# A change to a kernel

A Trainium2 kernel in raw Bass. Each change is traced through the code before it is run; then its result is given, and at the end why.

## The inputs

The reference program's inputs, by name, type and shape:

~~~text
x: float32 [100000, 16]
src: int32 [50000]
dst: int32 [50000]
edge_attr_2: float32 [50000, 2]
edge_attr_8: float32 [50000, 8]
edge_weight: float32 [50000]
node_vec1: float32 [100000, 1]
L0_gnn_weight: float32 [16]
L0_gnn_self_loop_weight: float32 []
L1_gnn_weight: float32 [4, 4, 16, 16]
L2_gnn_ln_g_n: float32 [16]
L2_gnn_ln_b_n: float32 [16]
L2_gnn_We_n: float32 [8, 128]
L2_gnn_be_n: float32 [128]
L2_gnn_Wr_n: float32 [16, 8]
L2_gnn_b_n: float32 [8]
L2_gnn_ln_g_r: float32 [16]
L2_gnn_ln_b_r: float32 [16]
L2_gnn_We_r: float32 [8, 128]
L2_gnn_be_r: float32 [128]
L2_gnn_Wr_r: float32 [16, 8]
L2_gnn_b_r: float32 [8]
L3_gnn_W_msg_tp: float32 [16, 8, 16]
L3_gnn_W_msg_lin: float32 [16, 16]
L3_gnn_W_upd_tp: float32 [16, 16, 16]
L3_gnn_W_upd_lin: float32 [16, 16]
~~~

## The kernel

This version passes the check below. Parts that the changes do not touch are left out, as marked.

~~~python
import concourse.bass as bass
from concourse import mybir
from contextlib import ExitStack
P = 128
N, E, D = 100000, 50000, 16
COLS = 784
NPAD = P * COLS
BC = 16
NB = COLS // BC
BW = BC * D
ROWS = 3
JB = 17
NBS = ROWS * JB
JW = JB * 28
CH = 112
NCH = COLS // CH
CW = CH * D
PER = CH // BC
FULL = N // COLS
LAST = N - FULL * COLS
WIDE = FULL // 16 * 16
ET = E // P
REST = E - ET * P
EC = 392
VS, GS = 14, 28
NAT = ET + 1
T = 440
G = 8
GROUPS = T // G
RING = 4
FD, FS = 21, 13
D_EW, D_SRC, D_LO, D_HI, D_REV, D_FWD = 0, 1, 2, 3, 4, 12
S_FWD, S_UV, S_DST, S_LO, S_HI = 0, 8, 10, 11, 12
T2 = 8
A9 = T2 + 1
HALF = 8
ZW = T
BLANKS = 20
EPS = 1e-5
class Steps:
    def __init__(self, eng, sem):
        self.eng, self.sem, self.k = eng, sem, 0
    def did(self, instruction):
        self.k += 1
        instruction.then_inc(self.sem, 1)
    def settle(self):
        self.eng.wait_ge(self.sem, self.k)
def build_gnn(nc, x_in, src_in, dst_in, attr2_in, attr8_in, attr8_rev_in, ew_in, w0_in, slw_in, w1_in,
# ... lines 49 to 52 left out
    ALU, ACT, AX = mybir.AluOpType, mybir.ActivationFunctionType, mybir.AxisListType
    NORM_MSG = float((D * T2) ** -0.5)
    NORM_UPD = float((D * D) ** -0.5)
    NORM_LIN = float(D ** -0.5)
    ctx = ExitStack()
    with ctx:
        def sb(name, shape, dt=f32):
            return ctx.enter_context(nc.sbuf_tensor(name, shape, dt))
        def sem(name):
            return ctx.enter_context(nc.semaphore(name))
        table = nc.dram_tensor("table", (NPAD, D), f32)
        rec_by = [nc.dram_tensor("edges_by_dst", (P * T, FD), f32),
                  nc.dram_tensor("edges_by_src", (P * T, FS), f32)]
        scan = [nc.dram_tensor(f"scan{s}", (P, T * BW), f32) for s in range(2)]
        scan_by_column = nc.dram_tensor("scan_by_column", (P, T * BW), f32)
# ... lines 68 to 93 left out
        shifts = [sb(f"shift{s}", [P, 1]) for s in range(2)]
        bias16 = sb("bias16", [P, D])
        w1raw = sb("w1raw", [P, 4 * D])
        w3raw = sb("w3raw", [P, P])
# ... lines 98 to 102 left out
        def stage(words, dt=f32):
            nonlocal at
            at += words
            ap = x[:, at - words:at]
            return ap.bitcast(dt) if dt != f32 else ap
# ... lines 108 to 111 left out
        OH = h[:, 0:NBS * EC // 2].bitcast(bf16).rearrange("p (j u) -> p j u", j=NBS)
        JG = NBS * GS
# ... lines 114 to 127 left out
        at_lo = [work[:, i * 1024:(i + 1) * 1024] for i in range(2)]
        spread = [work[:, 2048 + i * G * BW:2048 + (i + 1) * G * BW] for i in range(2)]
        tin = [work[:, 7168:7168 + CW], work[:, 0:CW]]
        sq = [work[:, (1 + i) * CW:(2 + i) * CW] for i in range(2)]
        nat_at = 0
        def late(words):
            nonlocal nat_at
            nat_at += words
            return natD[:, nat_at - words:nat_at]
# ... lines 137 to 156 left out
        def sums_at(c, j):
            if c % 2:
                return work[:, 2048 + j * BW:2048 + (j + 1) * BW]
            o = 2048 + j * BW if j < 4 else nat_at - (PER - j) * BW
            return natD[:, o:o + BW]
# ... lines 162 to 166 left out
        psK = ctx.enter_context(nc.psum_tensor("psK", [P, 2048], f32))
        psX = ctx.enter_context(nc.psum_tensor("psX", [P, 2048], f32))
        psT = psX[:, 0:512]
        psP = [psX[:, 512:1024], psX[:, 1024:1536]]
        psR = psX[:, 1536:2048]
        product_at = psP + [psK[:, 0:512], psK[:, 512:1024]]
        raw = [psR[:, 256 + i * P:256 + (i + 1) * P] for i in range(2)]
        psQ = [psX[:, 0:1024], psX[:, 1024:2048]]
        pre = [ps[:, :].rearrange("p (b c) -> p b c", c=512)[:, 0:ROWS, 0:JW] for ps in (psX, psK)]
# ... lines 176 to 178 left out
        CENTERED = [(psX[:, 0:1536], 0, 1536), (psK[:, 1792:2048], 1536, CW)]
# ... lines 180 to 200 left out
        w4_psum = sem("w4_psum")
        w4_ready = sem("w4_ready")
        stored = sem("stored")
        dve_step = sem("dve_step")
        names = ("taken", "outer", "bandT", "bandS", "prod", "used", "preact", "silu", "hats", "hatsraw",
                 "abs", "lo", "spread", "summed", "run")
        lacks = [("outer", "bandT", "bandS", "prod", "used", "preact", "silu", "hats", "hatsraw"),
                 ("taken", "preact", "silu"),
# ... lines 209 to 221 left out
        up = {n: sem(f"u_{n}") for n in unames}
        root_s = {n: sem(f"r_{n}") for n in ("rows", "rowsS", "seeded", "sums", "added")}
        def v3(ap, f=D):
            return ap.rearrange("p (u f) -> p u f", f=f)
        def node_rows(t):
            return t.ap().rearrange("(p c) f -> p (c f)", p=P)
        def slots(s):
            return rec_by[s].ap().rearrange("(p t) f -> p (t f)", p=P)
        def at_chunk(t, c):
            return t[:, c * CW:(c + 1) * CW]
        FIELDS = [FD, FS]
        ORDER = [0, 1, 0, 1]
        LO, HI, ROW = [D_LO, S_LO], [D_HI, S_HI], [D_SRC, S_DST]
        def field(l, k, f, n=1):
            F = FIELDS[ORDER[l]]
            return v3(rec[k][:, 0:G * F], F)[:, :, f:f + n]
        def turns(g, n):
            return g // n + 1
        def past(l, k, n):
            return l * ((GROUPS - k + n - 1) // n)
        def fetched(l, g):
            return 16 * (past(l, g % RING, RING) + turns(g, RING))
        def gathered(l, g):
            return 16 * G * (past(l, g % RING, RING) + turns(g, RING))
        def kept_runs(l, g):
            return 16 * (past(l, g % 2, 2) + turns(g, 2))
        MASKS = 12
        CLEARED = 12
        IDS = 16 * 4
        ATTRS = 16 * 8
        SMALL = 16 * 2
        WEIGHTS = 16 * (2 + 8 * 13)
        LATE = 16 * 9
        NATIVE = 16 * NAT
        def last_run(c):
            return max(GROUPS - 2, (T - 1 - (NB - PER * (c + 1))) // G)
        def landed_run(c):
            return (T - 1 - (NB - PER * (c + 1))) // G
        TWOS = COLS // 8 - GROUPS
        def root_block(g):
            return (2 * g, 2) if g < TWOS else (g + TWOS, 1)
        QUADS = CH // 4
        DEEP = 4
        LAG = DEEP - 1
        PARTS = [(0, 4), (4, 3), (7, 4), (11, 3)]
        def bank_S(c, j):
            return 8 * c + j
        def bank_U(c, j):
            return 8 * c + 4 + j
        def products(q):
            return (wide[q % DEEP].rearrange("p (u k i) -> p u k i", k=D, i=D),
                    halves[q % DEEP].rearrange("p (u k i) -> p u k i", k=D, i=D // 2))
        block = ctx.enter_context(nc.Block())
        @block.sync
        def _(sp):
            def load(o, i, signal):
                sp.dma_start(o, i).then_inc(signal, 16)
            sp.wait_ge(cleared, CLEARED)
            with nc.allow_non_contiguous_dma(reason="the last column of edges and small weights"):
# ... lines 281 to 288 left out
                def empty(s):
                    w = BLANKS * FIELDS[s]
                    sp.dma_start(slots(s).rearrange("p (k w) -> p k w", w=w),
                                 blank[s][:, None, :].to_broadcast([P, T // BLANKS, w]))\
                        .then_inc(zeroed[s], 16)
                sp.wait_ge(blanks, 4)
                empty(0)
                load(w0[:, :], w0_in[None, :].to_broadcast([P, D]), small_in)
                load(slw1[:, :], slw_in[None, :].to_broadcast([P, 1]), small_in)
                sp.wait_ge(unstaged, 1)
                sp.wait_ge(copied, 6)
# ... lines 300 to 303 left out
                sp.dma_start(x[FULL:FULL + 1, LAST * D:].rearrange("p (k w) -> p k w", k=D),
                             zeros[FULL:FULL + 1, None, 0:COLS - LAST].to_broadcast([1, D, COLS - LAST]))\
                    .then_inc(x_in_sem, 16)
                empty(1)
                load(bias16[:, 0:HALF], bias_n_in[None, :].to_broadcast([P, HALF]), weights)
                load(bias16[:, HALF:D], bias_r_in[None, :].to_broadcast([P, HALF]), weights)
                for v in range(8):
                    band = slice(D * v, D * v + D)
# ... lines 312 to 320 left out
                for l in range(4):
                    s, e = ORDER[l], ed[l]
                    F = FIELDS[s]
                    def fetch(g):
                        sp.dma_start(rec[g % RING][:, 0:G * F], slots(s)[:, g * (G * F):(g + 1) * (G * F)])\
                            .then_inc(rec_in[g % RING], 16)
                    def keep_run(g):
                        sp.wait_ge(e["run"], G * g + G)
                        to = scan_by_column if l == 3 else scan[l % 2]
                        sp.dma_start(to.ap()[:, g * (G * BW):(g + 1) * (G * BW)], accs[l][g % 2])\
                            .then_inc(run_out[g % 2], 16)
# ... lines 332 to 335 left out
                    if l == 0:
                        for v in range(8):
                            load(mlinT[0:D, D * v:D * v + D], Wmlin_in.rearrange("q h -> h q"), late_in)
                        load(v3(upd[0:D, :]), Wupd_in.rearrange("i h k -> h i k"), late_in)
                    for g in range(GROUPS - RING):
                        sp.wait_ge(e["spread"], g + 1)
                        sp.wait_ge(e["lo"], g + 1)
                        fetch(g + RING)
                        if g:
                            keep_run(g - 1)
                    def runs_out(g):
                        for q in (g - 1, g):
                            sp.wait_ge(run_out[q % 2], kept_runs(l, q))
                    def last_tiles(c):
                        return [sp.value_load(last[s][0:1, bass.ds(j + c * PER, 1)], min_val=0, max_val=T - 1)
                                for j in range(PER)]
                    def block_sums(c, tiles):
# ... lines 353 to 361 left out
                        for j, t in enumerate(tiles):
                            sp.dma_start(to[:, bass.ds(j * BW, BW)] if l < 3 else sums_at(c, j), whole.ap()[:, bass.ds(t * BW, BW)])\
                                .then_inc(signal, 16)
                    for g in range(GROUPS - RING - 1, GROUPS - 1):
                        keep_run(g)
                        if l and g == landed_run(0) + 2:
                            block_sums(0, last_tiles(0))
                    tiles = last_tiles(1 if l else 0)
                    sp.wait_ge(e["summed"], GROUPS * 2)
                    if l == 0:
                        sp.wait_ge(e["run"], GROUPS * G)
                    for c in range(NCH):
                        if l == 0 and c == 1:
                            keep_run(GROUPS - 1)
                        if l and c == 0:
                            continue
                        if l == 0 and c % 2:
                            continue
                        if c > 1:
                            tiles = last_tiles(c)
                        runs_out(last_run(c))
                        block_sums(c, tiles)
                        if l and c == 1:
                            keep_run(GROUPS - 1)
        @block.gpsimd
        def _(pool):
# ... lines 388 to 414 left out
            def place(s):
                F, nat = FIELDS[s], (natD, natS)[s]
                pool.wait_ge(zeroed[s], 16)
                pool.wait_ge(copied, 6)
                for v in range(VS):
                    pool.wait_ge(places[s], v + 1)
                    for u in range(v * GS, min(v * GS + GS, NAT)):
                        n = REST if u == ET else P
                        pool.indirect_dma_start(
                            out=rec_by[s].ap(), out_offset=bass.IndirectOffsetOnAxis(ap=pos[s][0:n, u:u + 1], axis=0),
                            in_=nat[0:n, u * F:(u + 1) * F], in_offset=None).then_inc(placed[s], 16)
            place(0)
            for l in range(4):
# ... lines 428 to 430 left out
                pool.wait_ge(nd[l]["store"], 16 * NCH)
                for g in range(GROUPS):
                    k = g % RING
                    pool.wait_ge(rec_in[k], fetched(l, g))
# ... lines 435 to 444 left out
            def finish(c):
                xs = x[:, bass.ds(c * CW, CW)]
                pool.wait_ge(up["emptied"], bank_U(c, 3) + 1)
                if c == 0:
                    pool.wait_ge(up["resid"], 1)
                nc.gpsimd.tensor_tensor(xs, xs, tC, ALU.add).then_inc(up["done"], 1)
            def update(c, first):
                for q in range(QUADS):
                    if q == 17 and not first:
                        finish(c - 1)
                    w, hf = products(q)
                    pool.wait_ge(up["used"], c * QUADS + (q + 1))
                    nc.gpsimd.tensor_tensor(hf, w[:, :, :, 0:8], w[:, :, :, 8:16], ALU.add).then_inc(up["half"], 1)
# ... lines 458 to 461 left out
        def _(pe):
# ... lines 463 to 484 left out
                def turn(c, tiles):
                    for b in tiles:
                        k = nc.tensor.transpose(psK[:, b * P:(b + 1) * P],
                                                h[:, c * CW + b * P:c * CW + (b + 1) * P], ident[:, :])
                        if b == 7 or b == 13:
                            k.then_inc(n["turned"], 1)
                def squares(c):
                    pe.wait_ge(n["square"], c + 1)
                    if c:
                        pe.wait_ge(n["varsum2"], c)
                    for b in range(CW // P):
                        k = nc.tensor.matmul(psV[:, b * 8:(b + 1) * 8], sq[0][:, b * P:(b + 1) * P],
                                             rowmask[:, :], start=True, stop=True)
                    k.then_inc(n["varsum"], 1)
# ... lines 499 to 517 left out
            for l in range(4):
# ... lines 519 to 528 left out
                def sums_of(q, tiles):
                    par = q % 2
                    for t in tiles:
                        o = t * BW
                        lo = at_lo[par][:, t * P:(t + 1) * P]
                        if l == 3:
                            for half in range(2):
                                k = nc.tensor.matmul(psK[:, o + half * P:o + (half + 1) * P],
                                                     spread[par][:, o + half * P:o + (half + 1) * P], lo,
                                                     start=True, stop=True)
                        else:
                            k = nc.tensor.matmul(psK[:, o:o + BW], lo, spread[par][:, o:o + BW], start=True, stop=True)
                        if t % 4 == 3:
                            k.then_inc(e["summed"], 1)
                def sums(q, half):
                    if half == 0:
                        pe.wait_ge(e["spread"], q + 1)
                        pe.wait_ge(e["lo"], q + 1)
                    if q:
                        pe.wait_ge(e["run"], q * G + (4 * half + 4 - G))
                    sums_of(q, range(4 * half, 4 * half + 4))
                def late_product(g, m):
                    s, row, high, w = parts[m]
                    if g == 1:
                        pe.wait_ge(e["used"], m + 1)
                    elif g > 1:
                        pe.wait_ge(e["run"], (g - 2) * G + 2 * (m - 1))
                    nc.tensor.matmul(psK[:, (m - 2) * 512:(m - 2) * 512 + w.shape[1]],
                                     featT[row:row + high, s * P:(s + 1) * P], w[row:row + high, :],
                                     start=True, stop=True).then_inc(e["prod"], 1)
                def upper_sums(g):
                    pe.wait_ge(e["spread"], g)
                    pe.wait_ge(e["lo"], g)
                    if g > 1:
                        pe.wait_ge(e["run"], (g - 1) * G)
                    sums_of(g - 1, range(4, 8))
                def lower_sums(g):
                    for b in range(2):
                        pe.wait_ge(e["used"], g * n + 3 + b)
                        sums_of(g - 1, (2 * b, 2 * b + 1))
                def product(g, m):
                    s, row, high, w = parts[m]
                    if g:
                        pe.wait_ge(e["used"], (g - 1) * n + (m + 1))
                    nc.tensor.matmul(psP[m % 2][:, 0:w.shape[1]], featT[row:row + high, s * P:(s + 1) * P],
                                     w[row:row + high, :],
                                     start=True, stop=True).then_inc(e["prod"], 1)
                def root_rows(g):
                    pe.wait_ge(root_s["rows"], g + 1)
                    for b in range(root_block(g)[1]):
                        nc.tensor.transpose(psT[:, 256 + b * P:256 + (b + 1) * P], rootH[:, b * P:(b + 1) * P],
                                            ident[:, :])
                def root_products(g):
                    pe.wait_ge(root_s["seeded"], g + 1)
                    pe.wait_ge(root_s["rowsS"], g + 1)
                    for b in range(root_block(g)[1]):
                        for s in range(2):
                            kk = nc.tensor.matmul(psR[:, b * P:(b + 1) * P],
                                                  rootT[:, (2 * s + b) * P:(2 * s + b + 1) * P],
                                                  Wroot[s], start=False, stop=s == 1, skip_group_check=True)
                    kk.then_inc(root_s["sums"], 1)
                def outer_products(g):
                    pe.wait_ge(e["outer"], g + 1)
                    for m in range(4):
                        a = nc.tensor.transpose(psT[:, m * P:(m + 1) * P], outer[:, m * P:(m + 1) * P], ident[:, :])
                    a.then_inc(e["bandT"], 1)
                    pe.wait_ge(e["bandS"], g + 1)
                    if g:
                        pe.wait_ge(e["used"], g)
                    for m in range(4):
                        a = nc.tensor.matmul(psP[0][:, m * P:(m + 1) * P], outerT[:, m * P:(m + 1) * P], W1[:, 0:P],
                                             start=True, stop=True)
                    a.then_inc(e["prod"], 1)
                for g in range(GROUPS):
                    k = g % RING
                    if l == 1:
# ... lines 605 to 621 left out
                    elif g:
                        for half in range(2):
                            sums(g - 1, half)
                sums(GROUPS - 1, 0)
                sums(GROUPS - 1, 1)
                if l == 1:
                    node_sums()
                    pe.wait_ge(nd[2]["varsum2"], NCH)
                    pe.wait_ge(late_in, LATE)
                    nc.tensor.matmul(psR[:, 0:256], mlinT[0:D, :], upd[0:D, :], start=True, stop=True)\
                        .then_inc(w4_psum, 1)
                    pe.wait_ge(w4_ready, 1)
            def next_bank(n):
                if n >= 4:
                    pe.wait_ge(up["emptied"], n - 3)
                return (n % 4) * 512
            def silu_rows(c, j):
                pe.wait_ge(up["silu"], 2 * c + (1 + j // 2))
                o = next_bank(bank_S(c, j))
                b0, nb = PARTS[j]
                for b in range(nb):
                    k = nc.tensor.transpose(psK[:, o + b * P:o + (b + 1) * P], tC[:, (b0 + b) * P:(b0 + b + 1) * P],
                                            ident[:, :])
                k.then_inc(up["filled"], 1)
            def step_update(c, j):
                o = next_bank(bank_U(c, j))
                b0, nb = PARTS[j]
                for b in range(nb):
                    k = nc.tensor.matmul(psK[:, o + b * P:o + (b + 1) * P],
                                         siluT[:, (b0 + b) * P:(b0 + b + 1) * P], Wfin, start=True, stop=True)
                k.then_inc(up["filled"], 1)
# ... lines 653 to 677 left out
        def _(act):
            S = nc.scalar
            act.wait_ge(attrs_in, ATTRS)
            nd_, ns_ = v3(natD[:, :], FD), v3(natS[:, :], FS)
            S.activation(nd_[:, :, D_REV:D_REV + T2], v3(r8_s, T2)[:, 0:NAT, :], ACT.Copy).then_inc(copied, 1)
            S.activation(nd_[:, :, D_FWD + 1:D_FWD + A9], v3(a8_s, T2)[:, 0:NAT, :], ACT.Copy).then_inc(copied, 1)
            S.activation(nd_[:, :, D_EW], ew_s[:, 0:NAT], ACT.Copy).then_inc(copied, 1)
            S.activation(ns_[:, :, S_FWD:S_FWD + T2], v3(a8_s, T2)[:, 0:NAT, :], ACT.Copy).then_inc(copied, 1)
            S.activation(ns_[:, :, S_UV:S_UV + 2], v3(a2_s, 2)[:, 0:NAT, :], ACT.Copy).then_inc(copied, 1)
            var = small[:, CH:2 * CH]
            total2, sdev2 = small2[:, 2 * CH:3 * CH], small2[:, 3 * CH:4 * CH]
            def square(n, c, which=""):
                act.wait_ge(n["center" + which], c + 1)
                S.activation(sq2 if which else sq[c % 2], at_chunk(h, c), ACT.Square).then_inc(n["square" + which], 1)
            def root(n, c):
                act.wait_ge(n["varsum"], c + 1)
                S.activation(sdevs[c % 2], var, ACT.Sqrt, bias=eps[:, :], scale=1.0 / D).then_inc(n["sdev"], 1)
            def store(n, c):
                act.wait_ge(n["norm"], c + 1)
                act.dma_start(at_chunk(node_rows(table), c), at_chunk(h, c)).then_inc(n["store"], 16)
            def nodes(l):
                n = nd[l]
                def scaled(c):
                    if c:
                        act.wait_ge(n["took"], c)
                    S.activation(mixb, at_chunk(h, c), ACT.Copy, scale=slw1[:, :]).then_inc(n["scaled"], 1)
                def relu(c):
                    act.wait_ge(n["mixed"], c + 1)
                    S.activation(mixb, mixb, ACT.Relu).then_inc(n["relu"], 1)
                def odd_sums(c):
                    for q in (last_run(c) - 1, last_run(c)):
                        act.wait_ge(run_out[q % 2], kept_runs(0, q))
                    if c >= 2:
                        act.wait_ge(n["mixed"], c - 1)
                    for j in range(0, PER):
                        t = act.value_load(last[0][0:1, bass.ds(j + c * PER, 1)], min_val=0, max_val=T - 1)
                        act.dma_start(tin[1][:, bass.ds(j * BW, BW)], scan[0].ap()[:, bass.ds(t * BW, BW)])\
                            .then_inc(n["load1"], 16)
                def square_turned(c):
                    if c:
                        act.wait_ge(n["varsum"], c)
                    S.activation(sq[0], psK[:, 0:CW], ACT.Square).then_inc(n["square"], 1)
                if l == 2:
                    def root2(c):
                        act.wait_ge(n["varsum2"], c + 1)
                        S.activation(sdev2, total2, ACT.Sqrt, bias=eps2, scale=1.0 / D).then_inc(n["sdev"], 1)
                    for c in range(NCH + 2):
                        if c < NCH:
                            if c:
                                act.wait_ge(n["center2"], c)
                            for i, (a, b) in enumerate(((0, 1024), (1024, CW))):
                                act.wait_ge(n["turned"], 2 * c + (i + 1))
                                S.activation(uA[:, a:b], psK[:, a:b], ACT.Relu).then_inc(n["relu"], 1)
                        if c >= 2:
                            store(n, c - 2)
                        if c < NCH:
                            square_turned(c)
                        if 1 <= c <= NCH:
                            root2(c - 1)
                        if c < NCH:
                            act.wait_ge(n["center2"], c + 1)
                            if c:
                                act.wait_ge(n["varsum2"], c)
                            for ps, a, b in CENTERED:
                                k = S.activation(sq2[:, a:b], ps, ACT.Square)
                            k.then_inc(n["square2"], 1)
                            for ps, a, b in CENTERED:
                                k = S.activation(h[:, c * CW + a:c * CW + b], ps, ACT.Copy)
                            k.then_inc(n["moved"], 1)
                    return
                if l == 1:
                    act.wait_ge(ed[0]["run"], GROUPS * G)
                    scaled(0)
                    act.wait_ge(ed[0]["summed"], GROUPS * 2)
                    odd_sums(1)
                for c in range(NCH + 1):
                    if l == 1 and c < NCH:
                        relu(c)
                        if c % 2 and c + 2 < NCH:
                            odd_sums(c + 2)
                        if c + 1 < NCH:
                            scaled(c + 1)
                    if c:
                        root(n, c - 1)
                    if c < NCH:
                        square(n, c)
                    if c:
                        store(n, c - 1)
            def edges(l):
                e = ed[l]
                def hat_factors(g):
                    k = g % RING
                    act.wait_ge(rec_in[k], fetched(l, g))
                    hv = hats[g % 2][:, :].rearrange("p (u c n) -> p u c n", c=2, n=4)
                    for m in range(4):
                        a = S.activation(hv[:, :, :, m], field(l, k, S_UV, 2), ACT.Abs, scale=1.5,
                                         bias=hatb[:, m:m + 1])
                    a.then_inc(e["hatsraw"], 1)
                    act.wait_ge(e["hatsraw"], g + 1)
                    S.activation(hats[g % 2][:, :], hats[g % 2][:, :], ACT.Relu, scale=-1.0, bias=one[:, :])\
                        .then_inc(e["hats"], 1)
                def partition_of(g):
                    to = at_lo[g % 2]
                    act.wait_ge(rec_in[g % RING], fetched(l, g))
                    if g >= 2:
                        act.wait_ge(e["summed"], (g - 1) * 2)
                    for t in range(G):
                        a = S.activation(to[:, t * P:(t + 1) * P], iota1[:, :], ACT.Abs,
                                         bias=field(l, g % RING, LO[ORDER[l]])[:, t, :])
                    a.then_inc(e["abs"], 1)
                    act.wait_ge(e["abs"], g + 1)
                    S.activation(to, to, ACT.Relu, scale=-1.0, bias=one[:, :]).then_inc(e["lo"], 1)
                def root_rows(g):
                    o, nb = root_block(g)
                    S.activation(rootH[:, 0:nb * P], h[:, o * P:(o + nb) * P], ACT.Copy).then_inc(root_s["rows"], 1)
                def features(g):
                    act.wait_ge(e["bandT"], g + 1)
                    if l == 1:
                        S.activation(outerT, psT, ACT.Copy).then_inc(e["bandS"], 1)
                        return
                    ps = psT[:, (g % 2) * P:(g % 2 + 1) * P]
                    if l == 2:
                        for s in range(2):
                            a = S.activation(featT[:, s * P:(s + 1) * P], ps, ACT.Relu,
                                             scale=gains[s][:, :], bias=shifts[s][:, :])
                    else:
                        a = S.activation(featT[:, 0:P], ps, ACT.Copy)
                    a.then_inc(e["bandS"], 1)
                    if l == 2:
                        w = root_block(g)[1] * P
                        if g:
                            act.wait_ge(root_s["added"], g)
                        S.activation(v3(psR[:, 0:w]), bias16[:, None, :].to_broadcast([P, w // D, D]), ACT.Copy)\
                            .then_inc(root_s["seeded"], 1)
                        for s in range(2):
                            a = S.activation(rootT[:, 2 * s * P:2 * s * P + w], psT[:, 256:256 + w], ACT.Relu,
                                             scale=gains[s][:, :], bias=shifts[s][:, :])
                        a.then_inc(root_s["rowsS"], 1)
                        if g + 1 < GROUPS:
                            root_rows(g + 1)
                if l == 1:
                    hat_factors(0)
                elif l == 2:
                    root_rows(0)
                for g in range(GROUPS):
                    if l:
                        features(g)
                    if l == 1 and g + 1 < GROUPS:
                        hat_factors(g + 1)
                    partition_of(g)
                    if l == 3:
                        act.wait_ge(e["preact"], g + 1)
                        S.activation(raw[g % 2], basis, ACT.Silu, scale=NORM_MSG).then_inc(e["silu"], 1)
            def expand():
                act.wait_ge(weights, WEIGHTS)
                for b in range(2):
                    half, other = slice(64 * b, 64 * b + 64), slice(64 - 64 * b, 128 - 64 * b)
                    S.activation(W1[half, half].rearrange("p (o a) -> p o a", a=4),
                                 w1raw[half, :].rearrange("p (a o) -> p o a", o=D), ACT.Copy)
                    S.activation(W1[half, other], w1raw[half, :], ACT.Copy, scale=0.0)
                for v in range(8):
                    m = rowmask[:, v:v + 1]
                    S.activation(W3[:, v * P:(v + 1) * P].rearrange("p (h j) -> p h j", j=T2),
                                 w3raw[:, :].rearrange("p (j h) -> p h j", h=D), ACT.Copy, scale=m)
                    for s in range(2):
                        w2 = v3(W2[s][:, v * 72:(v + 1) * 72], A9)
                        f, b = (0, T2) if s else (1, 0)
                        S.activation(w2[:, :, f:f + T2], w2raw[s][:, :].rearrange("p (t o) -> p o t", o=HALF),
                                     ACT.Copy, scale=m)
                        S.activation(w2[:, :, b], beraw[s][:, :], ACT.Copy, scale=m)
                        S.activation(Wroot[s][:, v * D:(v + 1) * D], wrraw[s][:, :], ACT.Copy, scale=m)
                    k = S.activation(Wfin[:, v * D:(v + 1) * D], wuraw[:, :], ACT.Copy, scale=m)
                k.then_inc(expanded, 1)
            for l in range(4):
                nodes(l)
                edges(l)
                if l == 0:
                    expand()
            HW = CW // 2
            def emptied(n, out, j, scale=1.0):
                act.wait_ge(up["filled"], n + 1)
                b0, nb = PARTS[j]
                o = (n % 4) * 512
                return S.activation(out[:, b0 * P:(b0 + nb) * P], psK[:, o:o + nb * P], ACT.Copy, scale=scale)\
                    .then_inc(up["emptied"], 1)
            def silu(c, half):
                act.wait_ge(up["preact"], 2 * c + (half + 1))
                S.activation(tC[:, half * HW:(half + 1) * HW], tD[:, half * HW:(half + 1) * HW], ACT.Silu,
                             scale=NORM_UPD).then_inc(up["silu"], 1)
            def move(c, j):
                emptied(bank_S(c, j), siluT, j)
            def take_update(c, j):
                emptied(bank_U(c, j), tC, j, NORM_LIN)
            def store_out(c):
                for a, b in ((0, WIDE), (WIDE, FULL)):
                    act.dma_start(out[a * COLS:b * COLS, :].rearrange("(p c) f -> p (c f)", c=COLS)
                                  [:, bass.ds(c * CW, CW)], x[a:b, bass.ds(c * CW, CW)]).then_inc(stored, 16)
            def step(c, first):
                if not first:
                    move(c - 1, 0)
                    move(c - 1, 1)
                    silu(c - 1, 1)
                    move(c - 1, 2)
                    move(c - 1, 3)
                    for j in range(4):
                        take_update(c - 1, j)
                if not first:
                    act.wait_ge(up["done"], c)
                silu(c, 0)
                if not first:
                    store_out(c - 1)
            for g in (GROUPS - 2, GROUPS - 1):
                act.wait_ge(run_out[g % 2], kept_runs(3, g))
            step(0, True)
            for c in range(1, NCH):
                step(c, False)
            move(NCH - 1, 0)
            move(NCH - 1, 1)
            silu(NCH - 1, 1)
            move(NCH - 1, 2)
            move(NCH - 1, 3)
            act.wait_ge(up["done"], NCH)
            store_out(NCH - 1)
            act.dma_start(out[FULL * COLS:N, :].rearrange("(p c) f -> p (c f)", p=1),
                          x[FULL:FULL + 1, 0:LAST * D]).then_inc(stored, 16)
            act.wait_ge(stored, 16 * (2 * NCH + 1))
        @block.vector
        def _(dve):
            V = nc.vector
            own = Steps(dve, dve_step)
            def clear(t, value=0.0):
                V.memset(t, value).then_inc(cleared, 1)
            for t in ids:
                clear(t[:, ET:EC].bitcast(f32))
            clear(ew_s[:, ET:])
            clear(a2_s[:, 2 * ET:])
            clear(a8_s[:, T2 * ET:])
            clear(r8_s[:, T2 * ET:])
            clear(zeros)
            clear(first128, -1.0)
            clear(eps[:, :], EPS)
            clear(wrraw[0][:, :])
            clear(wrraw[1][:, :])
            clear(v3(natD[:, :], FD)[:, :, D_FWD:D_FWD + 1], 1.0)
            for m in range(4):
                own.did(V.memset(hatb[:, m:m + 1], 1.5 - m))
            own.did(V.memset(one[:, :], 1.0))
            own.did(V.memset(onesf, 1.0))
            def bc(ap, f=D):
                return ap[:, :, None].to_broadcast([P, ap.shape[1], f])
            def keys(s):
                n = ids[s]
# ... lines 930 to 947 left out
            def sort(s):
                for b in range(ROWS):
# ... lines 950 to 953 left out
                    V.tensor_tensor(OH[:, own_rows, ET:EC], OH[:, own_rows, ET:EC],
                                    padmask[:, None, :].to_broadcast([P, JB, 2]), ALU.mult).then_inc(in_block, 1)
                if s == 0:
                    keys(1)
                    V.sem_inc(unstaged, 1)
                    V.sem_inc(copied, 1)
                A, B, C, I = tiny
# ... lines 961 to 963 left out
                def b4(t):
                    return t.rearrange("p (b j) -> p b j", b=ROWS)
# ... lines 966 to 993 left out
                for v in range(VS):
# ... lines 995 to 997 left out
                    own.settle()
                    with nc.allow_low_precision(reason="one whole number below 2**24 and zeros"):
                        own.did(V.tensor_reduce(posi[0], value.rearrange("p (j g) -> p g j", g=GS), AX.X, ALU.add))
                    own.settle()
# ... lines 1002 to 1018 left out
            def load_wait(n, c):
                dve.wait_ge(n[f"load{c % 2}"], 16 * PER * (c // 2 + 1))
            def mean_of(t, m):
                own.did(V.tensor_reduce(m, v3(t), AX.X, ALU.add))
            def center(t, m, c, done):
                V.scalar_tensor_tensor(v3(at_chunk(h, c)), bc(m), -1.0 / D, v3(t), ALU.mult, ALU.add).then_inc(done, 1)
# ... lines 1025 to 1028 left out
                def mix(c):
                    load_wait(n, c)
                    dve.wait_ge(n["scaled"], c + 1)
                    V.tensor_tensor(mixb, mixb, tin[c % 2], ALU.add).then_inc(n["mixed"], 1)
# ... lines 1033 to 1060 left out
            def nodes_twice(n):
                own.did(V.memset(eps2, EPS * EPS))
                own.did(V.scalar_tensor_tensor(v3(centering), rowmask[:, :, None].to_broadcast([P, 8, D]), -1.0 / D,
                                               v3(ident[:, :]), ALU.mult, ALU.add))
                for c in range(NCH + 2):
# ... lines 1066 to 1089 left out
            def edges(l):
                s, e = ORDER[l], ed[l]
                acc = accs[l]
                def columns(g):
                    dve.wait_ge(rec_in[g % RING], fetched(l, g))
                    own.did(V.tensor_tensor(v3(at_hi[g % 2][:, :], BC), iota16[:, None, :].to_broadcast([P, G, BC]),
                                            field(l, g % RING, HI[s]).to_broadcast([P, G, BC]), ALU.is_equal))
                def spread_out(g):
                    par = g % 2
                    V.tensor_tensor(spread[par].rearrange("p (u c f) -> p u c f", c=BC, f=D),
                                    v3(at_hi[par][:, :], BC)[:, :, :, None].to_broadcast([P, G, BC, D]),
                                    v3(raw[par])[:, :, None, :].to_broadcast([P, G, BC, D]), ALU.mult)\
                        .then_inc(e["spread"], 1)
                def run(q):
                    par = q % 2
                    for t in range(G):
                        if l == 2:
                            if t == 0:
                                dve.wait_ge(e["summed"], q * 2 + 2)
                        elif t % 4 == 0:
                            dve.wait_ge(e["summed"], q * 2 + (t // 4 + 1))
                        if t == 0 and q >= 2:
                            dve.wait_ge(run_out[par], kept_runs(l, q - 2))
                        if t or q:
                            dve.wait_ge(e["run"], q * G + t)
                        was = acc[par][:, (t - 1) * BW:t * BW] if t else acc[1 - par][:, (G - 1) * BW:G * BW]
                        V.scalar_tensor_tensor(acc[par][:, t * BW:(t + 1) * BW], was,
                                               keep[s][:, q * G + t:q * G + t + 1], psK[:, t * BW:(t + 1) * BW],
                                               ALU.mult, ALU.add).then_inc(e["run"], 1)
                def hat_of(k, coordinate):
                    return hats[k % 2][:, :].rearrange("p (u c n) -> p u c n", c=2, n=4)[:, :, coordinate, :]
                def outer_rows(g):
                    k = g % RING
                    dve.wait_ge(e["hats"], g + 1)
                    dve.wait_ge(gath[k], gathered(l, g))
                    V.tensor_tensor(outer.rearrange("p (u b i) -> p u b i", b=4, i=D),
                                    v3(rows[k][:, :])[:, :, None, :].to_broadcast([P, G, 4, D]),
                                    hat_of(k, 1)[:, :, :, None].to_broadcast([P, G, 4, D]), ALU.mult)\
                        .then_inc(e["outer"], 1)
                def messages(g):
                    k, par = g % RING, g % 2
                    if l == 0:
                        dve.wait_ge(gath[k], gathered(l, g))
                        V.tensor_tensor(v3(raw[par]), v3(rows[k][:, :]),
                                        field(l, k, D_EW).to_broadcast([P, G, D]), ALU.mult).then_inc(e["taken"], 1)
                        columns(g)
                        dve.wait_ge(e["taken"], g + 1)
                        own.did(V.tensor_tensor(v3(raw[par]), v3(raw[par]),
                                                w0[:, None, :].to_broadcast([P, G, D]), ALU.mult))
                    elif l == 1:
                        columns(g)
                        dve.wait_ge(e["prod"], g + 1)
                        V.tensor_tensor(prod[:, 0:512].rearrange("p (u o a) -> p u o a", o=D, a=4),
                                        psP[0].rearrange("p (u o a) -> p u o a", o=D, a=4),
                                        hat_of(k, 0)[:, :, None, :].to_broadcast([P, G, D, 4]), ALU.mult)\
                            .then_inc(e["used"], 1)
                        dve.wait_ge(e["used"], g + 1)
                        own.did(V.tensor_reduce(v3(raw[par]), prod[:, 0:512].rearrange("p (u o a) -> p u o a", o=D, a=4),
                                                AX.X, ALU.add))
                        if g + 1 < GROUPS:
                            outer_rows(g + 1)
                    elif l == 2:
                        columns(g)
                        for m in range(4):
                            side, q = m // 2, m % 2
                            dve.wait_ge(e["prod"], g * 4 + (m + 1))
                            at = field(l, k, D_REV if side else D_FWD, A9)[:, 4 * q:4 * q + 4, None, :]
                            V.tensor_tensor(prod[:, 0:G * D * A9]
                                            .rearrange("p (u s o t) -> p s u o t", s=2, o=HALF, t=A9)
                                            [:, side, 4 * q:4 * q + 4, :, :],
                                            product_at[m][:, 0:288].rearrange("p (u o t) -> p u o t", o=HALF, t=A9),
                                            at.to_broadcast([P, 4, HALF, A9]), ALU.mult).then_inc(e["used"], 1)
                        dve.wait_ge(e["used"], g * 4 + 4)
                        dve.wait_ge(root_s["sums"], g + 1)
                        own.did(V.tensor_reduce(raw[par], prod[:, 0:G * D * A9].rearrange("p (n t) -> p n t", t=A9),
                                                AX.X, ALU.add))
                    else:
                        columns(g)
                        for m in range(2):
                            dve.wait_ge(e["prod"], g * 2 + (m + 1))
                            V.tensor_tensor(prod[:, m * 512:(m + 1) * 512].rearrange("p (u h j) -> p u h j", h=D, j=T2),
                                            psP[m % 2].rearrange("p (u h j) -> p u h j", h=D, j=T2),
                                            field(l, k, S_FWD, T2)[:, 4 * m:4 * m + 4, None, :]
                                            .to_broadcast([P, 4, D, T2]), ALU.mult).then_inc(e["used"], 1)
                        dve.wait_ge(e["used"], g * 2 + 2)
                        V.tensor_reduce(v3(basis), prod[:, 0:1024].rearrange("p (u h j) -> p u h j", h=D, j=T2),
                                        AX.X, ALU.add).then_inc(e["preact"], 1)
                def root(g):
                    o, nb = root_block(g)
                    xs = x[:, o * P:(o + nb) * P]
                    dve.wait_ge(root_s["sums"], g + 1)
                    V.tensor_tensor(xs, xs, psR[:, 0:nb * P], ALU.add).then_inc(root_s["added"], 1)
                if l == 1:
                    dve.wait_ge(placed[1], NATIVE)
                own.did(V.memset(acc[1][:, (G - 1) * BW:G * BW], 0.0))
                own.settle()
                if l == 1:
                    outer_rows(0)
                def residual(g):
                    o, nb = root_block(g)
                    xs, hs = [t[:, o * P:(o + nb) * P] for t in (x, h)]
                    k = V.tensor_tensor(xs, xs, hs, ALU.add)
                    if g == GROUPS - 1:
                        k.then_inc(up["resid"], 1)
                for g in range(GROUPS):
                    messages(g)
                    if l == 3:
                        residual(g)
                        if g:
                            run(g - 1)
                        dve.wait_ge(e["silu"], g + 1)
                    own.settle()
                    spread_out(g)
                    if l != 3 and g:
                        run(g - 1)
                    if l == 2:
                        root(g)
                run(GROUPS - 1)
            dve.wait_ge(masks, MASKS)
            own.did(V.tensor_scalar(iota16[:, :], iota1[:, 0:BC], -1.0, None, ALU.add))
            dve.wait_ge(cleared, CLEARED)
            dve.wait_ge(ids_in, IDS)
            keys(0)
            sort(0)
            sort(1)
            dve.wait_ge(small_in, SMALL)
            own.did(V.tensor_scalar_add(slw1[:, :], slw1[:, :], 1.0))
            own.settle()
            dve.wait_ge(kept, 2)
            for s in range(2):
                dve.wait_ge(zeroed[s], 16)
            for l in range(4):
                nodes(l)
                if l == 2:
                    dve.wait_ge(w4_psum, 1)
                    for v in range(8):
                        k = V.tensor_scalar(W4[:, v * 256:(v + 1) * 256].rearrange("p (k i) -> p i k", k=D),
                                            v3(psR[:, 0:256]), rowmask[:, v:v + 1], NORM_LIN, ALU.mult, ALU.mult)
                    k.then_inc(w4_ready, 1)
                edges(l)
            def halved(c, q):
                dve.wait_ge(up["half"], c * QUADS + (q + 1))
                k = V.tensor_reduce(v3(tD[:, 64 * q:64 * q + 64]), products(q)[1], AX.X, ALU.add)
                if (q + 1) % (QUADS // 2) == 0:
                    k.then_inc(up["preact"], 1)
            def update(c, first):
                for q in range(QUADS):
                    if first and q == 2:
                        dve.wait_ge(run_out[1], kept_runs(3, GROUPS - 2))
                    dve.wait_ge(up["prod"], c * QUADS + (q + 1))
                    V.tensor_tensor(products(q)[0], psQ[q % 2].rearrange("p (u k i) -> p u k i", k=D, i=D),
                                    v3(h[:, bass.ds(c * CW + 64 * q, 64)])[:, :, None, :].to_broadcast([P, 4, D, D]),
                                    ALU.mult).then_inc(up["used"], 1)
                    if q >= LAG:
                        if q == LAG and not first:
                            dve.wait_ge(up["silu"], 2 * c - 1)
                        if q == LAG + QUADS // 2 and not first:
                            dve.wait_ge(up["silu"], 2 * c)
                        halved(c, q - LAG)
                    elif not first:
                        halved(c - 1, QUADS + q - LAG)
            update(0, True)
            for c in range(1, NCH):
                update(c, False)
            for q in range(QUADS - LAG, QUADS):
                halved(NCH - 1, q)
            for j, (b0, nb) in enumerate(PARTS):
                n = bank_U(NCH - 1, j)
                dve.wait_ge(up["filled"], n + 1)
                xs = x[:, (NCH - 1) * CW + b0 * P:(NCH - 1) * CW + (b0 + nb) * P]
                o = (n % 4) * 512
                k = V.scalar_tensor_tensor(xs, psK[:, o:o + nb * P], NORM_LIN, xs, ALU.mult, ALU.add)
            k.then_inc(up["done"], 1)
_INS = ["x", "src", "dst", "edge_attr_2", "edge_attr_8", "edge_attr_8_reversed", "edge_weight", "L0_gnn_weight",
        "L0_gnn_self_loop_weight", "L1_gnn_weight", "L2_gnn_ln_g_n", "L2_gnn_ln_b_n", "L2_gnn_We_n",
        "L2_gnn_be_n", "L2_gnn_Wr_n", "L2_gnn_b_n", "L2_gnn_ln_g_r", "L2_gnn_ln_b_r", "L2_gnn_We_r",
        "L2_gnn_be_r", "L2_gnn_Wr_r", "L2_gnn_b_r", "L3_gnn_W_msg_tp", "L3_gnn_W_msg_lin",
        "L3_gnn_W_upd_tp", "L3_gnn_W_upd_lin"]
def kernel(**inputs):
    import numpy as _np
    import concourse.bacc as _bacc
    from concourse import mybir as _mybir
    from concourse.bass_utils import run_bass_kernel_spmd as _run
    nc = _bacc.Bacc("TRN2", target_bir_lowering=False, num_devices=1)
    inputs["edge_attr_8_reversed"] = _np.ascontiguousarray(_np.asarray(inputs["edge_attr_8"])[::-1])
    arrays, args = {}, []
    for name in _INS:
        a = _np.ascontiguousarray(inputs[name])
        a = a.reshape(a.shape or (1,))
        arrays[f"in_{name}_dram"] = a
        args.append(nc.dram_tensor(f"in_{name}_dram", a.shape, _mybir.dt.from_np(a.dtype), kind="ExternalInput").ap())
    out = nc.dram_tensor("out_0_dram", (N, D), _mybir.dt.float32, kind="ExternalOutput").ap()
    build_gnn(nc, *args, out)
    r = _run(nc, [arrays], core_ids=[0])
    return r.results[0]["out_0_dram"]
~~~

## The check

Each version is built for the chip and then run in the instruction-level simulator with its race detector on. The run must end, and the outputs must be finite and agree with the reference within bounds. A version can fail by a data race, a semaphore race, a deadlock, NaN or inf, wrong values, a read of memory that it has not written, or a refusal by the build. The simulator fills memory that was never written with NaN and refuses most reads of bytes that still belong to an earlier tile.

## Change 1, to the kernel above

~~~diff
--- before.py
+++ after.py
@@ -790,6 +790,10 @@
                 def root_rows(g):
                     o, nb = root_block(g)
                     S.activation(rootH[:, 0:nb * P], h[:, o * P:(o + nb) * P], ACT.Copy).then_inc(root_s["rows"], 1)
+                def seed(g):
+                    w = root_block(g)[1] * P
+                    S.activation(v3(psR[:, 0:w]), bias16[:, None, :].to_broadcast([P, w // D, D]), ACT.Copy)\
+                        .then_inc(root_s["seeded"], 1)
                 def features(g):
                     act.wait_ge(e["bandT"], g + 1)
                     if l == 1:
@@ -805,10 +809,6 @@
                     a.then_inc(e["bandS"], 1)
                     if l == 2:
                         w = root_block(g)[1] * P
-                        if g:
-                            act.wait_ge(root_s["added"], g)
-                        S.activation(v3(psR[:, 0:w]), bias16[:, None, :].to_broadcast([P, w // D, D]), ACT.Copy)\
-                            .then_inc(root_s["seeded"], 1)
                         for s in range(2):
                             a = S.activation(rootT[:, 2 * s * P:2 * s * P + w], psT[:, 256:256 + w], ACT.Relu,
                                              scale=gains[s][:, :], bias=shifts[s][:, :])
@@ -819,12 +819,17 @@
                     hat_factors(0)
                 elif l == 2:
                     root_rows(0)
+                    act.wait_ge(w4_ready, 1)
+                    seed(0)
                 for g in range(GROUPS):
                     if l:
                         features(g)
                     if l == 1 and g + 1 < GROUPS:
                         hat_factors(g + 1)
                     partition_of(g)
+                    if l == 2 and g + 1 < GROUPS:
+                        act.wait_ge(e["spread"], g + 1)
+                        seed(g + 1)
                     if l == 3:
                         act.wait_ge(e["preact"], g + 1)
                         S.activation(raw[g % 2], basis, ACT.Silu, scale=NORM_MSG).then_inc(e["silu"], 1)
@@ -1198,12 +1203,12 @@
                         if g:
                             run(g - 1)
                         dve.wait_ge(e["silu"], g + 1)
+                    if l == 2:
+                        root(g)
                     own.settle()
                     spread_out(g)
                     if l != 3 and g:
                         run(g - 1)
-                    if l == 2:
-                        root(g)
                 run(GROUPS - 1)
             dve.wait_ge(masks, MASKS)
             own.did(V.tensor_scalar(iota16[:, :], iota1[:, 0:BC], -1.0, None, ALU.add))
~~~

### Trace

1. Hunks in order.
 - ACT gains `seed(g)`: it writes `psR[:, 0:w]` from `bias16` and increments `root_s["seeded"]`.
 - In `features`, the `added` wait and the seeding go. The `rootT` activations and `rowsS` stay.
 - ACT l == 2 prologue: after `root_rows(0)`, a wait `w4_ready >= 1`, then `seed(0)`.
 - ACT loop: after `partition_of(g)`, for l == 2 and g + 1 < GROUPS, a wait `e["spread"] >= g + 1`, then `seed(g + 1)`.
 - DVE `edges(2)`: `root(g)` moves from after `run(g - 1)` to before `own.settle()` and `spread_out(g)`.

2. Users of the bank. `psR = psX[:, 1536:2048]` is one 2 KiB bank. In layer 2's edge loop columns 0:256 take the seed and the root products, after the earlier w4 product. Columns 256:512 hold `raw[0]` and `raw[1]`. Every ACT, PE and DVE access to that bank needs ordering, even where columns differ, because the Trainium skill's PSUM page says two engines collide on bank and quadrant.

3. Could `seed(0)` meet the w4 use of columns 0:256? PE writes them with `start=True`, then `w4_psum`. DVE reads `v3(psR[:, 0:256])` in eight `tensor_scalar` instructions, the last carrying `w4_ready`. These follow `nodes(2)` on DVE's FIFO queue. ACT waits `w4_ready >= 1`. PE also waits it before layer 2, and its next printed write into this bank is `root_products(0)`, behind `seeded >= 1`. DVE's next is the `raw[0]` reduce, behind `root_s["sums"] >= 1`. Ordered.

4. Can that new wait deadlock? PE's w4 product needs `nd[2]["varsum2"] >= NCH` and `late_in`. ACT has already issued all of `nodes(2)`, including every `square2`, when it reaches the wait. The bodies of `node_sums` and `nodes_twice` are left out, but ACT previously could not get through `features(0)` without a PE `bandT`, which stands behind PE's own `w4_ready` wait. The new wait asks nothing more of the other engines.

5. First trip, g = 0. ACT: `seed(0)` makes seeded 1; `features(0)` writes `featT`, bandS 1, then `rootT`, rowsS 1, then `root_rows(1)`. `partition_of(0)` follows. ACT then waits spread >= 1. DVE: `columns(0)`, four used increments, waits sums >= 1, reduces into `raw[0]`, does `root(0)` (sums >= 1 already met), settles, and issues `spread_out(0)`. PE's `root_products(0)` needs seeded >= 1 and rowsS >= 1, both given before ACT blocks. ACT then does `seed(1)`.

6. Does spread 1 prove that `root(0)` has finished reading psR? `root(0)` increments only `added`, which now has no printed waiter. DVE is strict FIFO, according to the Trainium skill's PSUM page, and `spread_out(g)`, a later DVE instruction than `root(g)`, increments `e["spread"]` on its own completion. The vector page warns about same-engine visibility of a write, whereas here the concern is an earlier read followed by another engine's write. The same completion form carries `k.then_inc(w4_ready, 1)` over eight reads. The `raw[0]` read is in the incrementing instruction itself. `seed(1)` therefore starts after both reads.

7. After spread 1, which DVE accesses to the bank could overlap `seed(1)`? `run(g - 1)` reads only psK. `messages(1)` reads psP and psK in its four multiplies. The reduce into `raw[1]` comes only after `root_s["sums"] >= 2`, which PE gives after `seeded >= 2`, that is after `seed(1)`. `root(1)` has the same wait. PE's `root_products(1)` also stands behind seeded 2. Closed for all three engines.

8. Middle trip, g = 20. Entering, seeded is 21. `features(20)` needs bandT 21; rowsS becomes 21. DVE reaches sums 21, reduces into `raw[0]`, does `root(20)`, and `spread_out(20)` gives 21. ACT waits spread >= 21; seeded becomes 22. Ahead of this spread DVE needs `run(18)`, whose sums need spread 19 and lo 19, both long issued. `late_product(20, 3)` waits run >= 18 * 8 + 4 = 148, met by `run(18)`.

9. Could ACT's block on spread g + 1 hold up something spread g + 1 needs? PE needs from ACT for group g: rows, bandS, rowsS, seeded (all g + 1), and lo g + 1. All come before the block. Even an early PE `root_rows(g + 1)` needs rows g + 2, issued inside `features(g)`. A PE wait for something that ACT issues after the block, such as bandS g + 2, ahead of group g's products would close a cycle; `featT` and `rootT` are single buffers, which makes such an order implausible. The middle of PE's loop is left out, so this is not fully shown. SP's `fetch` and `keep_run` use spread and lo, never seeded.

10. The removed `added` wait also protected `rootT`: formerly ACT could not overwrite it before `root(g - 1)`, which required `sums`. Now before `features(g + 1)`, spread >= g + 1 follows `root(g)`, hence sums g + 1, hence PE's reads of `rootT` and of `featT` by the products DVE consumed. The protection is at least as strong.

11. Seeded no longer implies that ACT has passed bandT or bandS of that group. The one printed waiter, `root_products`, also waits `rowsS >= g + 1`, incremented after both `rootT` writes. The psT reads are covered by that wait as before.

12. Accumulation bits. `start=False` adds where bits are set. The w4 matmul with `start=True` set columns 0:256 on all 128 partitions, and no printed layer-2 matmul clears this bank. ACT writes leave bits alone, so the bias survives and products add to it. Ordering of seed before matmul is unchanged.

13. Sizes and last trip. TWOS = 98 - 55 = 43; `seed(42)` writes 256 columns and `seed(43)` 128, matching `root_products` and `root`. At g = 54 there is no further seed; seeded ends at 55, as PE's last wait asks. `bias16` was read after `weights` was awaited in `expand()`. The operand shapes and dtype are the former ones.

14. The moved `root(g)` writes x, which `spread_out` does not touch. `own.settle()` still waits for the raw reduce. The x values are next read in `nodes(3)`, before layer 3's `residual`. The last `root(54)` now precedes spread 55, which PE's final sums await and whose `summed` DVE awaits in `run(54)`; its completion is ordered before layer 3.

15. Weighing: the riskiest access is `seed(g + 1)` into the bank DVE has just read, closed by `act.wait_ge(e["spread"], g + 1)` with `root(g)` placed ahead of `spread_out(g)`. The unseen PE loop order leaves a small risk of a cycle. The forecast is a pass.

Verdict before the run: it passes the check (chance of passing: 88 in 100).

### Result

The version passed the check.

## Why change 1 passed

A near version failed with a data race:

~~~text
PsumBankConflict: PSUM bank conflict (core 0): Activation WRITE(psX) and the earlier DVE READ(psX) both use PSUM bank 7, partitions 0-31, and nothing orders them: the earlier instruction is DVE instruction #1941 and engine Activation is only synchronized with DVE instructions through #1940.
Prior Instruction I-27568 : DVE TensorTensor wait:S[dve_step]>=638 out=[dt.float32@work_set+2048:[[9216, 128], [1, 2048]]] in=[dt.float32@at_hi0_set:[[128, 128], [1, 128], [0, 16]], dt.float32@psX_set+1792:[[2048, 128], [16, 8], [0, 16], [1, 16]]] op=AluOpType.mult  update:S[e2_spread]++1
[cut]
~~~

From that version to this one:

~~~diff
--- before.py
+++ after.py
@@ -829,5 +829,5 @@
                     partition_of(g)
                     if l == 2 and g + 1 < GROUPS:
-                        act.wait_ge(root_s["added"], g + 1)
+                        act.wait_ge(e["spread"], g + 1)
                         seed(g + 1)
                     if l == 3:
~~~

`seed(g + 1)` writes columns 0:256 of `psR`. `spread_out(g)` reads `raw[g % 2]` in columns 256:512 of the same 2 KiB bank, so disjoint columns do not help. The Trainium skill's PSUM page states the rule: two engines on one bank and quadrant must be ordered, whatever the address.

This is the easiest place to break. It is held by `act.wait_ge(e["spread"], g + 1)`, because `spread_out(g)` itself increments `e["spread"]`. The moved `root(g)` now stands ahead of it on DVE, so one wait covers both reads.

The near version waited `root_s["added"]` at `g + 1`, which `root(g)` gives one engine instruction too early. Its message names bank 7, an Activation WRITE and a DVE READ. The DVE instruction updates `S[e2_spread]` and reads `psX_set+1792`; 1792 is 1536 + 256, the start of `raw[0]`, so this is `spread_out` at an even g. Activation was synchronised through #1940, likely `root(g)`, while the read is #1941. The message gives only `WRITE(psX)`, but `seed` is the only printed Activation instruction in the layer-2 edge loop that writes `psX`, so the write is `seed(g + 1)`.

The next DVE reads or writes of the bank, the `raw` reduce and `root(g + 1)`, wait for `root_s["sums"]`, which PE gives only after `seeded`.

On a chip. No chip run of this version is shown, and a pass in the simulator leaves that open.

The trace in hindsight. The forecast was right. Step 6 decided it: it names the `raw[0]` read as the incrementing instruction, which is exactly the access the near version left open. Step 2 had already put `raw` and the seed in one bank. Step 7 closed the later DVE accesses. One side remark in step 9 is inexact: `keep_run` waits `e["run"]`, while the `spread` and `lo` waits stand before `fetch` in SP's loop; neither uses `seeded`, so its conclusion holds. Recounted: run 148 in step 8 is 18 * 8 + 4, TWOS is 98 - 55 = 43, and seeded ends at 55.

Step 9 rested on left-out PE lines and on the guess "makes such an order implausible"; the pass settles that no such cycle exists in the build as simulated. Step 4 rested partly on the unseen `nodes_twice` and `node_sums`; that doubt is settled likewise. The near fault was not raised as a second fault, and the passing version does not have it.

To carry over. When a PSUM write is moved earlier on one engine, list every access by the other engines to that whole bank, other columns included, and check that the new wait covers the last access of each of those engines, directly or through the waits of the engine that increments: an increment on that access or on a later compute instruction of that engine covers it, one on the instruction before it does not.
